# A change to a kernel

A Trainium2 kernel in raw Bass. Each change is traced through the code before it is run; then its result is given, and at the end why.

## The inputs

From the reference program:

~~~python
kernel_name = 'mk_xattn_ffn_d1_seqx_r2_c2380f'
_drawn_inputs = setup_inputs
def setup_inputs(seed: int=0):
    np.random.seed(seed)
    _w = jnp.asarray
    def _rec_inputs():
        import jax
        import jax.numpy as jnp
        _rk = jax.random.key(seed)
        x = -0.0003929 + 0.9999 * jax.random.normal(jax.random.fold_in(_rk, 1), (8, 512, 2048), jnp.float32)
        _lenS = 512 - jax.random.randint(jax.random.fold_in(_rk, 7), (8,), 0, max(1, 512 // 4) + 1, jnp.int32)
        _lenS2 = 512 - jax.random.randint(jax.random.fold_in(_rk, 8), (8,), 0, max(1, 512 // 4) + 1, jnp.int32)
        _ctx_4096P = jax.random.normal(jax.random.fold_in(_rk, 11), (8, 16, 2048), jnp.float32)
        _ctx_4096c = jax.random.dirichlet(jax.random.fold_in(_rk, 511), 0.3 * jnp.ones((16,), jnp.float32), (8, 512))
        _ctx_4096t = jnp.einsum('bsk,bkd->bsd', _ctx_4096c, _ctx_4096P)
        _ctx_4096t = _ctx_4096t * jax.lax.rsqrt(jnp.mean(jnp.square(_ctx_4096t)) + 1e-12) * 0.953939
        ctx_4096 = 2.81802e-05 + 1.00001 * (_ctx_4096t + 0.3 * jax.random.normal(jax.random.fold_in(_rk, 611), (8, 512, 2048), jnp.float32))
        return (x, ctx_4096)
    x, ctx_4096 = _rec_inputs()
    def _L0_xattn_setup():
        import jax, jax.numpy as jnp
        import numpy as np
        EMB_DIM = 256
        HEADS = 8
        key = jax.random.key(seed)
        kq, kk, kv = jax.random.split(key, 3)
        B, C, N = (8, EMB_DIM, 2048)
        q = jax.random.normal(kq, (B, C, N), dtype=jnp.float32)
        k = jax.random.normal(kk, (B, C, N), dtype=jnp.float32)
        v = jax.random.normal(kv, (B, C, N), dtype=jnp.float32)
        return {'q': q, 'k': k, 'v': v}
    _L0_xattn_all = _L0_xattn_setup()
    _L0_xattn_in = {k: v for k, v in _L0_xattn_all.items() if k in ()}
    del _L0_xattn_all
    def _L0_ffn_setup():
        import jax, jax.numpy as jnp
        import numpy as np
        LORA_SCALE = 16.0 / jnp.sqrt(16.0)
        TOP_K = 2
        key = jax.random.key(seed)
        k1, k2, k3, k4 = jax.random.split(key, 4)
        B_, S, D, O, E, R = (4, 1024, 2048, 2048, 4, 16)
        x = jax.random.normal(k1, (B_, S, D), dtype=jnp.float32)
        router_w = jax.random.normal(k2, (E, D), dtype=jnp.float32) * 0.02
        A = jax.random.normal(k3, (E, R, D), dtype=jnp.float32) * 0.02
        B = jax.random.normal(k4, (O,), dtype=jnp.float32)
        B = jax.random.normal(k4, (E, O, R), dtype=jnp.float32) * 0.02
        return {'x': x, 'router_w': router_w, 'A': A, 'B': B}
    _L0_ffn_all = _L0_ffn_setup()
    _L0_ffn_in = {k: v for k, v in _L0_ffn_all.items() if k in ('router_w', 'A', 'B')}
    del _L0_ffn_all
    return {'x': x, 'ctx_4096': ctx_4096, 'L0_ffn_router_w': _L0_ffn_in['router_w'], 'L0_ffn_A': _L0_ffn_in['A'], 'L0_ffn_B': _L0_ffn_in['B']}
def setup_inputs(seed=0):
    import zlib
    import numpy as np
    out = dict(_drawn_inputs(seed))
    spreads = {}
    factors = {}
    for name, (base, spread) in spreads.items():
        noise = np.random.default_rng([zlib.crc32(name.encode()), seed]).standard_normal(out[name].shape)
        drawn = base * np.exp(spread * noise) if base else spread * noise
        out[name] = jnp.asarray(drawn.astype(out[name].dtype))
    for name, factor in factors.items():
        out[name] = (out[name] * factor).astype(out[name].dtype)
    return out
~~~

## The kernel

This version passes the check below. Parts that the changes do not touch are left out, as marked.

~~~python
from contextlib import ExitStack
import concourse.bass as bass
from concourse import mybir
P = 128
ALU = mybir.AluOpType
ACT = mybir.ActivationFunctionType
AX = mybir.AxisListType
F32 = mybir.dt.float32
F32R = mybir.dt.float32r
BF16 = mybir.dt.bfloat16
EPS = 1e-5
LORA_SCALE = 4.0
G = 4
CH = 4
NCH = G * CH
DH = 64
E = 4
R = 16
ER = E * R
NQ = ER + E + 1
COL_SUM = ER + E
COL_SQ = 72
COL_BEATS = 74
COL_RANK = COL_BEATS + 2 * E * E
COL_GREC = COL_RANK + E
COL_GSCALE = COL_GREC + 2
COL_MID = COL_GSCALE + 2
VW = P + 2
C_IDENT = 0
C_ONES = P
C_ORDER = 2 * P
C_HALF = 2 * P + 2 * E * E
C_WIDTH = C_HALF + 2
def after(eng, sem, value):
    if value > 0:
        eng.wait_ge(sem, value)
def xattn_lora_moe_kernel(nc, x, xt, ctxt, wt, bt, consts, out):
    N = x.shape[-1]
    NT = x.shape[0] * x.shape[1] // P
    NP = NT // 2
    W = N // G
# ... lines 42 to 44 left out
    FIRST = -10
    LAST = 4 * NT + 20
    with ExitStack() as stack:
        def sb(name, shape, dt=F32):
            return stack.enter_context(nc.sbuf_tensor(name, shape, dt))
        def bank(name, shape=(P, 512)):
            return stack.enter_context(nc.psum_tensor(name, list(shape), F32))
        def sem(name):
            return stack.enter_context(nc.semaphore(name))
        ctx_sb = sb("ctx_sb", [P, 4, NCH // 2, VW, 2])
        ek_sb = sb("ek_sb", [P, 2, NCH, P])
        x_sb = sb("x_sb", [P, 4, N])
        y_sb = sb("y_sb", [P, 8, NCH, P])
        attnT = sb("attnT", [P, 4, W])
        sq_a = sb("sq_a", [P, 2, H2])
# ... lines 60 to 62 left out
        max_n = sb("max_n", [P, 2, P])
# ... lines 64 to 67 left out
        rz = sb("rz", [P, 2])
        bn_parts = sb("bn_parts", [P, 4, G, 6])
        bn_out = sb("bn_out", [P, 4, 2])
# ... lines 71 to 79 left out
        var2e = sb("var2e", [P, 2])
        rstd2 = sb("rstd2", [P, 2])
        logits = sb("logits", [P, 2, E])
        lmax = sb("lmax", [P, 2])
        below_max = sb("below_max", [P, 2, E])
        beats_m = sb("beats_m", [P, 2, E, 2 * E])
        gexp = sb("gexp", [P, 2, E])
        gsel = sb("gsel", [P, 2, E])
        gsum = sb("gsum", [P, 2])
        gates = sb("gates", [P, 2, E])
        mid = sb("mid", [P, 2, 2 * ER])
        midT = sb("midT", [P, 2, 2 * P], F32R)
        cst = sb("cst", [P, C_WIDTH])
        w_sb = sb("w_sb", [P, NCH, NQ])
        w_mean = sb("w_mean", [P, ER + E])
        b_hi = sb("b_hi", [P, N], F32R)
        b_lo = sb("b_lo", [P, N], F32R)
        ident = cst[:, C_IDENT:C_IDENT + P]
        ones = cst[:, C_ONES:C_ONES + P]
        order_mask = cst[:, C_ORDER:C_ORDER + 2 * E * E]
        minus_half = cst[:, C_HALF:C_HALF + 1]
        b_rows = sq_a[:].rearrange("p h n -> p (h n)")
        kv_ps = [bank("kv_ps0"), bank("kv_ps1")]
        raw_ps = [bank("raw_ps0", (P, 2, 256)), bank("raw_ps1", (P, 2, 256))]
        num_ps = bank("num_ps", (P, 2, 512))
        delta_ps = bank("delta_ps", (P, 2, 512))
        max_ps = delta_ps[:, 0, 0:P]
        ctx_landed = [sem(f"ctx_landed{i}") for i in range(4)]
        x_landed = [sem(f"x_landed{i}") for i in range(4)]
        y_landed = [sem(f"y_landed{i}") for i in range(8)]
        out_stored = [sem(f"out_stored{i}") for i in range(8)]
        last_stored = sem("last_stored")
        cst_landed = sem("cst_landed")
        w_landed = sem("w_landed")
        b_landed = sem("b_landed")
        maxT_done = sem("maxT_done")
        kmaxT_done = sem("kmaxT_done")
        kv_done = sem("kv_done")
        num_done = sem("num_done")
        raw_done = sem("raw_done")
        sq_done = sem("sq_done")
        sq_folded = sem("sq_folded")
        sq_summed = sem("sq_summed")
# ... lines 123 to 136 left out
        b_hi_made = sem("b_hi_made")
        max_made = sem("max_made")
        kmax_made = sem("kmax_made")
        bn_parts_made = sem("bn_parts_made")
        bn_made = sem("bn_made")
# ... lines 142 to 144 left out
        rz_made = sem("rz_made")
# ... lines 146 to 148 left out
        b_lo_made = sem("b_lo_made")
# ... lines 150 to 152 left out
        logits_made = sem("logits_made")
        lmax_made = sem("lmax_made")
# ... lines 155 to 159 left out
        gsum_made = sem("gsum_made")
        grec_made = sem("grec_made")
        gscale_made = sem("gscale_made")
# ... lines 163 to 172 left out
        rstd2_made = sem("rstd2_made")
        def tile_at(q, offset):
            t, g = divmod(q - offset, 4)
            return (t, g) if 0 <= t < NT else (None, g)
        def tile_in(q, offset):
            t, g = divmod(q - offset, 4)
            return t if g == 0 and 0 <= t < NT else None
        def pair_in(q, offset):
            p, r = divmod(q - offset, 8)
            return p if r == 0 and 0 <= p < NP else None
        def delta_at(q):
            p, i = divmod(q - 22, 8)
            return (p, i) if 0 <= p < NP else (None, i)
        def adds_until(q):
            return max(0, min((q - 22) // 2, 4 * NP))
        def chunks(g):
            return slice(g * CH, (g + 1) * CH)
        def cols(g):
            return slice(g * W, (g + 1) * W)
        def pair_slots(p):
            return slice(2 * (p % 4), 2 * (p % 4) + 2)
        block = stack.enter_context(nc.Block())
        @block.sync
        def _(sp):
            PIECES = 2
            CP = NCH // 2 // PIECES
            XW = N // PIECES
            YC = NCH // PIECES
            def load_ctx(t, k):
                c = slice(k * CP, (k + 1) * CP)
                sp.dma_start(ctx_sb[:, t % 4, c, :, :].rearrange("p a c b -> p a (c b)"),
                             ctxt[t][:, c, :, :].rearrange("p a c b -> p a (c b)")).then_inc(ctx_landed[t % 4], 16)
            def load_x(t, k):
                c = slice(k * XW, (k + 1) * XW)
                sp.dma_start(x_sb[:, t % 4, c], x_rows[t * P:(t + 1) * P, c]).then_inc(x_landed[t % 4], 16)
            def load_y(t, k):
                c = slice(k * YC, (k + 1) * YC)
                sp.dma_start(y_sb[:, t % 8, c, :], xt[t][:, c, :]).then_inc(y_landed[t % 8], 16)
            def store(t, k):
                c = slice(k * YC, (k + 1) * YC)
                sp.dma_start(out[t, :, c, :].rearrange("p j c -> p (j c)"),
                             y_sb[:, t % 8, c, :].rearrange("p j c -> p (j c)")).then_inc(out_stored[t % 8], 16)
            def store_last(i):
                c = slice(4 * i, 4 * i + 4)
                sp.dma_start(out[NT - 2:NT, :, c, :].rearrange("t p j c -> p t (j c)"),
                             y_sb[:, pair_slots(NP - 1), c, :].rearrange("p t j c -> p t (j c)")
                             ).then_inc(last_stored, 16)
            def whole(load, t):
                for k in range(PIECES):
                    load(t, k)
            def quarters_done(q, offset):
                return min(q - offset + 1, 4 * NT)
            sp.dma_start(cst[:], consts).then_inc(cst_landed, 16)
            whole(load_ctx, 0)
            whole(load_x, 0)
            whole(load_ctx, 1)
            sp.dma_start(w_sb[:], wt).then_inc(w_landed, 16)
            whole(load_x, 1)
            whole(load_ctx, 2)
            whole(load_y, 0)
            sp.dma_start(b_rows, bt).then_inc(b_landed, 16)
            whole(load_y, 1)
            whole(load_x, 2)
            whole(load_ctx, 3)
            STEP = 4 // PIECES
            for q in range(0, 4 * NT + 28, STEP):
                last = q + STEP - 1
                p, r = divmod(q - 26, 8)
                if 0 <= p < NP - 1:
                    t, k = 2 * p + r // STEP % 2, r // (2 * STEP)
                    after(sp, raw_done, quarters_done(q - 1, 8))
                    sp.wait_ge(out_made, 4 * p + 4 // PIECES * (k + 1))
                    store(t, k)
                t, r = divmod(q + 10, 4)
                if 3 <= t < NT:
                    after(sp, num_done, 4 * (t - 4) + r + STEP)
                    load_x(t, r // STEP)
                t, r = divmod(q, 4)
                if 2 <= t < NT:
                    after(sp, raw_done, quarters_done(q, 8))
                    if t >= 8:
                        sp.wait_ge(out_stored[t % 8], 16 * PIECES * (t // 8))
                    load_y(t, r // STEP)
                t, r = divmod(q + 16, 4)
                if t < NT:
                    sp.wait_ge(kv_done, 4 * (t - 4) + r + STEP)
                    load_ctx(t, r // STEP)
            for i in range(4):
                sp.wait_ge(out_made, 4 * (NP - 1) + i + 1)
                store_last(i)
            for k in range(8):
                uses = len(range(k, NT - 2, 8))
                sp.wait_ge(out_stored[k], 16 * PIECES * uses)
            sp.wait_ge(last_stored, 16 * 4)
        @block.gpsimd
        def _(pool):
            def shift(t, g):
                if t is None:
                    return
                if g == 0:
                    pool.wait_ge(row_made, t + 1)
                after(pool, kv_done, 4 * (t - 2) + g + 1)
                pool.tensor_tensor(ek_sb[:, t % 2, chunks(g), :].rearrange("p (a b) c -> p a b c", b=2),
                                   ctx_sb[:, t % 4, 2 * g:2 * g + 2, 1:P + 1, :].rearrange("p a c b -> p a b c"),
                                   kmax_row[:, t % 2, :].unsqueeze(1).unsqueeze(1).to_broadcast([P, 2, 2, P]),
                                   ALU.subtract).then_inc(shifted, 1)
            def add_x(t, g):
                if t is None:
                    return
                if g == 0:
                    pool.wait_ge(y_landed[t % 8], 32 * (t // 8 + 1))
                pool.wait_ge(attn_made, 4 * t + g + 1)
                y = y_sb[:, t % 8, chunks(g), :].rearrange("p j c -> p (j c)")
                pool.tensor_tensor(y, attnT[:, g, :], y, ALU.add).then_inc(x1_made, 1)
            def root1(t):
                if t is None:
                    return
                i = t % 4
                pool.wait_ge(var1e_made, t + 1)
                pool.tensor_tensor(rstd1[:, i:i + 1], var1e[:, i:i + 1], minus_half, ALU.pow).then_inc(rstd1_made, 1)
            def root2(p):
                if p is None:
                    return
                pool.wait_ge(negmean2_made, p + 1)
                pool.tensor_tensor(mean_sq[:], negmean2[:], negmean2[:], ALU.mult).then_inc(mean_sq_made, 1)
                pool.wait_ge(ex2_made, p + 1)
                pool.wait_ge(mean_sq_made, p + 1)
                pool.tensor_tensor(var2e[:], ex2[:], mean_sq[:], ALU.subtract).then_inc(var2e_made, 1)
                pool.wait_ge(var2e_made, p + 1)
                pool.tensor_tensor(rstd2[:], var2e[:], minus_half.to_broadcast([P, 2]),
                                   ALU.pow).then_inc(rstd2_made, 1)
            pool.memset(kv_sb[:], 0.0).then_inc(kv_zeroed, 1)
            pool.wait_ge(kv_zeroed, 1)
            for h in range(2):
                den = h * (DH + 1) + DH
                pool.memset(kv_sb[h * DH:(h + 1) * DH, :, den:den + 1], 1.0).then_inc(kv_ones_made, 1)
                pool.wait_ge(kv_ones_made, h + 1)
            pool.wait_ge(cst_landed, 16)
            for q in range(FIRST, LAST + 1, 2):
                root1(tile_in(q, 2))
                root2(pair_in(q, 18))
                for k in range(2):
                    shift(*tile_at(q + k, -2))
                    add_x(*tile_at(q + k, 6))
        @block.tensor
        def _(pe):
            def turn_max(t):
                if t is None:
                    return
                pe.wait_ge(max_made, 2 * t + 2)
                after(pe, out_made, adds_until(4 * t - 4))
                pe.transpose(max_ps, max_n[:, t % 2, :], ident).then_inc(maxT_done, 1)
            def spread_kmax(t):
                if t is None:
                    return
                pe.wait_ge(kmax_made, t + 1)
                after(pe, kv_copied, 2 * t - 2)
                pe.transpose(kv_ps[t % 2][:, P:2 * P], kmax[:, t % 2:t % 2 + 1].to_broadcast([P, P]),
                             ident).then_inc(kmaxT_done, 1)
            def kv(t, g):
                if t is None:
                    return
                if g == 0:
# ... lines 336 to 339 left out
                for j in range(g * CH, (g + 1) * CH):
                    for h in range(2):
                        d = slice(h * DH, (h + 1) * DH)
                        v = slice(h * (DH + 1), (h + 1) * (DH + 1))
                        mm = pe.matmul(kv_ps[t % 2][d, h:h + DH + 1], ek_sb[:, t % 2, j, d],
# ... lines 345 to 389 left out
            def sum_squares(t):
                if t is None:
                    return
                p, odd = divmod(t, 2)
                pe.wait_ge(sq_summed, t + 1)
                pe.matmul(raw_ps[p % 2][:, odd, COL_SQ:COL_SQ + 2], sq_sum[:, t % 2, :], ones[:, 0:2],
                          start=False, stop=True, skip_group_check=True).then_inc(sq_done, 1)
            def turn_mid(p):
                if p is None:
                    return
                pe.wait_ge(mid_made, 2 * p + 2)
                for d in range(2):
                    pe.transpose(raw_ps[p % 2][:, d, COL_MID:COL_MID + P], mid[:, d, :], ident).then_inc(midT_done, 1)
            def delta(p, i):
                if p is None:
                    return
                if i == 0:
                    pe.wait_ge(lo_made, p + 1)
                    if p == 0:
                        pe.wait_ge(b_hi_made, 1)
                        pe.wait_ge(b_lo_made, 4)
                if i % 2 == 0:
                    after(pe, out_made, 4 * p + i // 2)
# ... lines 413 to 419 left out
            def sum_w():
                pe.wait_ge(w_landed, 16)
                for j in range(NCH):
                    mm = pe.matmul(raw_ps[1][:, 0, 0:NQ], ones, w_sb[:, j, :], start=(j == 0), stop=(j == NCH - 1))
                mm.then_inc(w_summed, 1)
# ... lines 425 to 444 left out
        def _(act):
            def spread_row(t):
                if not 0 <= t < NT:
                    return
                act.wait_ge(kmaxT_done, t + 1)
                after(act, shifted, 4 * (t - 1))
                act.activation(kmax_row[:, t % 2, :], kv_ps[t % 2][:, P:2 * P], ACT.Copy).then_inc(row_made, 1)
            def sum_x(t):
                if not 0 <= t < NT or t % 2 == 0:
                    return
                act.wait_ge(x_landed[t % 4], 32 * (t // 4 + 1))
                after(act, x_squared, t // 2)
                act.activation(junk[:], x_sb[:, t % 4, :], ACT.Copy,
                               accum_out=x_sum[:, t % 4:t % 4 + 1]).then_inc(x_summed, 1)
            def square_x(t):
                if not 0 <= t < NT or t % 2 == 0:
                    return
                act.wait_ge(negmean1_made, t // 2 + 1)
                act.activation(junk[:], x_sb[:, t % 4, :], ACT.Square, bias=negmean1[:, t % 4:t % 4 + 1],
                               accum_out=x_sq[:, t % 4:t % 4 + 1]).then_inc(x_squared, 1)
            def keys(t, h):
                if not 0 <= t < NT:
                    return
                act.wait_ge(shifted, 4 * t + 2 * h + 2)
                k = ek_sb[:, t % 2, 8 * h:8 * h + 8, :].rearrange("p j c -> p (j c)")
                act.activation(k, k, ACT.Exp).then_inc(ek_made, 1)
            def queries(t, h):
                if not 0 <= t < NT:
                    return
                act.wait_ge(nbias1_made, t + 1)
                half = x_sb[:, t % 4, h * H2:(h + 1) * H2]
                act.activation(half, half, ACT.Exp, bias=nbias1[:, t % 4:t % 4 + 1],
                               scale=rstd1[:, t % 4:t % 4 + 1]).then_inc(q_made, 1)
            def square_x1(t, h):
                if not 0 <= t < NT:
                    return
                act.wait_ge(x1_made, 4 * t + 2 * h + 2)
                after(act, sq_folded, t if h else t - 1)
                if t == 0 and h == 0:
                    act.wait_ge(b_lo_made, 4)
                to = sq_b[:] if h else sq_a[:, t % 2, :]
                act.activation(to, y_sb[:, t % 8, 8 * h:8 * h + 8, :].rearrange("p j c -> p (j c)"),
                               ACT.Square).then_inc(sq_made, 1)
            def copy_kv(t):
                if not 0 <= t < NT:
                    return
                act.wait_ge(rz_made, 2 * t + 2)
                after(act, num_done, 4 * (t - 1))
                if t == 0:
                    act.wait_ge(kv_ones_made, 2)
                for h in range(2):
                    d = slice(h * DH, (h + 1) * DH)
                    act.activation(kv_sb[d, t % 2, h * (DH + 1):h * (DH + 1) + DH], kv_ps[t % 2][d, 1:DH + 1], ACT.Copy,
                                   scale=rz[d, t % 2:t % 2 + 1]).then_inc(kv_copied, 1)
            def copy_squares(t):
                if not 0 <= t < NT:
                    return
                act.wait_ge(sq_folded, t + 1)
                after(act, sq_done, t - 1)
                act.activation(sq_sum[:, t % 2, :], kv_ps[(t + 1) % 2][:, 2 * P:3 * P], ACT.Copy,
                               scale=1.0 / 32.0).then_inc(sq_summed, 1)
            def gate_exp(p):
                if p is None:
                    return
                act.wait_ge(rstd2_made, p + 1)
                act.wait_ge(below_made, p + 1)
                for d in range(2):
                    act.activation(gexp[:, d, :], below_max[:, d, :], ACT.Exp,
                                   scale=rstd2[:, d:d + 1]).then_inc(gexp_made, 1)
            def mid_high(p):
                if p is None:
                    return
                act.wait_ge(midT_done, 2 * p + 2)
                after(act, delta_done, 8 * (p - 1))
                act.activation(midT[:, p % 2, :].rearrange("p (d c) -> p d c", d=2),
                               raw_ps[p % 2][:, :, COL_MID:COL_MID + P], ACT.Copy).then_inc(hi_made, 1)
            act.wait_ge(cst_landed, 16)
            act.activation(junk[:, 0:P], ident, ACT.Exp).then_inc(tables_loaded, 1)
            act.wait_ge(tables_loaded, 1)
            for q in range(FIRST, LAST + 1, 2):
                T = q // 4
                if q % 4 == 0:
# ... lines 527 to 529 left out
                    spread_row(T + 1)
                    mid_high(pair_in(q, 20))
                    square_x1(T - 2, 0)
                    queries(T - 1, 0)
                    sum_x(T + 1)
                else:
                    keys(T, 1)
                    square_x1(T - 2, 1)
                    gate_exp(pair_in(q, 18))
                    queries(T - 1, 1)
                    square_x(T + 1)
                if q == 4:
                    act.wait_ge(w_summed, 1)
                    act.activation(w_mean[:], raw_ps[1][:, 0, 0:ER + E], ACT.Copy,
                                   scale=1.0 / N).then_inc(w_mean_made, 1)
                if q == 2:
                    act.wait_ge(b_landed, 16)
                    act.activation(b_hi[:], b_rows, ACT.Copy).then_inc(b_hi_made, 1)
        @block.vector
        def _(dve):
            def max_part(t, g):
                if t is None:
                    return
                if g == 0:
                    dve.wait_ge(ctx_landed[t % 4], 32 * (t // 4 + 1))
                    after(dve, maxT_done, t - 1)
                c = slice(g * 32, g * 32 + DH)
                dve.tensor_reduce(max_n[:, t % 2, c],
                                  ctx_sb[:, t % 4, :, 1 + g * 32:1 + DH + g * 32, :].rearrange("p a c b -> p c a b"),
                                  AX.XY, ALU.max).then_inc(max_made, 1)
            def max_whole(t):
                if t is None:
                    return
                dve.wait_ge(maxT_done, t + 1)
                after(dve, kmaxT_done, t - 1)
                dve.tensor_reduce(kmax[:, t % 2:t % 2 + 1], max_ps, AX.X, ALU.max).then_inc(kmax_made, 1)
            def bn_part(t, g):
                if t is None or t % 2:
                    return
                if g == 0:
                    dve.wait_ge(x_landed[t % 4], 32 * (t // 4 + 1))
                dve.bn_stats(bn_parts[:, t % 4, g, :], x_sb[:, t % 4, cols(g)]).then_inc(bn_parts_made, 1)
            def ln1_mean(t):
                if t is None or t % 2 == 0:
                    return
                dve.wait_ge(x_summed, t // 2 + 1)
                dve.tensor_scalar(negmean1[:, t % 4:t % 4 + 1], x_sum[:, t % 4:t % 4 + 1], -1.0 / N, None,
                                  ALU.mult).then_inc(negmean1_made, 1)
            def ln1_var(t):
                if t is None:
                    return
                i = t % 4
                if t % 2:
                    dve.wait_ge(x_squared, t // 2 + 1)
                    dve.tensor_scalar(var1e[:, i:i + 1], x_sq[:, i:i + 1], 1.0 / N, EPS, ALU.mult,
                                      ALU.add).then_inc(var1e_made, 1)
                else:
                    dve.wait_ge(bn_parts_made, 2 * t + 4)
                    dve.bn_aggr(bn_out[:, i, :], bn_parts[:, i, :, :].rearrange("p g s -> p (g s)")).then_inc(bn_made, 1)
                    dve.wait_ge(bn_made, t // 2 + 1)
                    dve.tensor_scalar(var1e[:, i:i + 1], bn_out[:, i, 1:2], EPS, None, ALU.add).then_inc(var1e_made, 1)
            def ln1_bias(t):
                if t is None:
                    return
                i = t % 4
                dve.wait_ge(rstd1_made, t + 1)
                if t % 2:
                    dve.tensor_scalar(nbias1[:, i:i + 1], negmean1[:, i:i + 1], rstd1[:, i:i + 1], None,
                                      ALU.mult).then_inc(nbias1_made, 1)
                else:
                    dve.tensor_scalar(nbias1[:, i:i + 1], bn_out[:, i, 0:1], rstd1[:, i:i + 1], -1.0, ALU.mult,
                                      ALU.mult).then_inc(nbias1_made, 1)
            def kv_recip(t):
                if t is None:
                    return
                dve.wait_ge(kv_done, 4 * t + 4)
                after(dve, kv_copied, 2 * t - 2)
                for h in range(2):
                    d = slice(h * DH, (h + 1) * DH)
                    den = h * (DH + 1)
                    dve.reciprocal(rz[d, t % 2:t % 2 + 1], kv_ps[t % 2][d, den:den + 1]).then_inc(rz_made, 1)
            heads = num_ps[:, :, 0:4 * (DH + 1)].rearrange("p b (k w) -> p b k w", w=DH + 1)
            def normalise(t, g):
                if t is None:
                    return
                dve.wait_ge(num_done, 4 * t + g + 1)
                dve.reciprocal(rden[:], heads[:, :, :, DH]).then_inc(rden_made, 1)
                dve.wait_ge(rden_made, 4 * t + g + 1)
                after(dve, x1_made, 4 * (t - 1) + g + 1)
                dve.tensor_tensor(attnT[:, g, :].rearrange("p (b k d) -> p b k d", b=2, d=DH),
                                  heads[:, :, :, 0:DH], rden[:].unsqueeze(3).to_broadcast([P, 2, CH, DH]),
                                  ALU.mult).then_inc(attn_made, 1)
            def add_delta(p, i):
                if p is None:
                    return
                dve.wait_ge(delta_done, 8 * p + i + 2)
                y = y_sb[:, pair_slots(p), 2 * i:2 * i + 4, :]
                dve.tensor_tensor(y, delta_ps[:].rearrange("p b (j t c) -> p t (b j) c", j=2, t=2), y,
                                  ALU.add).then_inc(out_made, 1)
            def gate_centre(p):
                raw = raw_ps[p % 2]
                dve.wait_ge(raw_done, 8 * p + 8)
                dve.wait_ge(sq_done, 2 * p + 2)
                dve.tensor_scalar(negmean2[:], raw[:, :, COL_SUM], -1.0 / N, None, ALU.mult).then_inc(negmean2_made, 1)
                dve.tensor_scalar(ex2[:], raw[:, :, COL_SQ], 1.0 / N, EPS, ALU.mult, ALU.add).then_inc(ex2_made, 1)
            def gate_logits(p):
                lg = raw_ps[p % 2][:, :, ER:ER + E]
                dve.wait_ge(raw_done, 8 * p + 8)
                dve.tensor_copy(logits[:], lg).then_inc(logits_made, 1)
                dve.tensor_reduce(lmax[:], lg, AX.X, ALU.max).then_inc(lmax_made, 1)
            def gate_below(p):
                dve.wait_ge(lmax_made, p + 1)
                dve.tensor_tensor(below_max[:], raw_ps[p % 2][:, :, ER:ER + E],
                                  lmax[:].unsqueeze(2).to_broadcast([P, 2, E]), ALU.subtract).then_inc(below_made, 1)
            def centre_weights():
                dve.wait_ge(w_mean_made, 1)
                w = w_sb[:, :, 0:ER + E]
                dve.tensor_tensor(w, w, w_mean[:].unsqueeze(1).to_broadcast([P, NCH, ER + E]),
                                  ALU.subtract).then_inc(w_centred, 1)
            def beats(p):
                return raw_ps[p % 2][:, :, COL_BEATS:COL_BEATS + 2 * E * E].rearrange("p t (i j) -> p t i j", i=E)
            def gate_beats(p, part):
                dve.wait_ge(logits_made, p + 1)
                them = raw_ps[p % 2][:, :, ER:ER + E].unsqueeze(2).to_broadcast([P, 2, E, E])
                it = logits[:].unsqueeze(3).to_broadcast([P, 2, E, E])
                dve.tensor_tensor(beats(p)[:, :, :, part * E:(part + 1) * E], them, it,
                                  ALU.is_ge if part else ALU.is_gt).then_inc(beats_made, 1)
            def gate_mask(p):
                dve.wait_ge(beats_made, 2 * p + 2)
                dve.tensor_tensor(beats_m[:].rearrange("p t i j -> p t (i j)"),
                                  raw_ps[p % 2][:, :, COL_BEATS:COL_BEATS + 2 * E * E],
                                  order_mask.unsqueeze(1).to_broadcast([P, 2, 2 * E * E]),
                                  ALU.mult).then_inc(beats_masked, 1)
            def rank(p):
                return raw_ps[p % 2][:, :, COL_RANK:COL_RANK + E]
            def gate_rank(p):
                dve.wait_ge(beats_masked, p + 1)
                dve.tensor_reduce(rank(p), beats_m[:], AX.X, ALU.add).then_inc(rank_made, 1)
            def gate_select(p):
                dve.wait_ge(rank_made, p + 1)
                dve.wait_ge(gexp_made, 2 * p + 2)
                dve.scalar_tensor_tensor(out=gsel[:], in0=rank(p), scalar=2.0, in1=gexp[:], op0=ALU.is_lt,
                                         op1=ALU.mult).then_inc(gsel_made, 1)
            def gate_sum(p):
                dve.wait_ge(gsel_made, p + 1)
                dve.tensor_reduce(gsum[:], gsel[:], AX.X, ALU.add).then_inc(gsum_made, 1)
            def gate_scale(p):
                grec = raw_ps[p % 2][:, :, COL_GREC]
                gscale = raw_ps[p % 2][:, :, COL_GSCALE]
                dve.wait_ge(gsum_made, p + 1)
                dve.reciprocal(grec, gsum[:]).then_inc(grec_made, 1)
                dve.wait_ge(grec_made, p + 1)
                dve.scalar_tensor_tensor(out=gscale, in0=grec, scalar=LORA_SCALE, in1=rstd2[:], op0=ALU.mult,
                                         op1=ALU.mult).then_inc(gscale_made, 1)
                dve.wait_ge(gscale_made, p + 1)
                dve.tensor_tensor(gates[:], gscale.unsqueeze(2).to_broadcast([P, 2, E]), gsel[:],
                                  ALU.mult).then_inc(gates_made, 1)
            def gate_mid(p):
                dve.wait_ge(gates_made, p + 1)
                after(dve, midT_done, 2 * p)
                for d in range(2):
                    dve.tensor_tensor(
                        mid[:, d, :].rearrange("p (k e r) -> p k e r", k=2, e=E),
                        raw_ps[p % 2][:, d, 0:ER].rearrange("p (e r) -> p e r", e=E).unsqueeze(1)
                        .to_broadcast([P, 2, E, R]),
                        gates[:, d, :].unsqueeze(1).unsqueeze(3).to_broadcast([P, 2, E, R]),
                        ALU.mult).then_inc(mid_made, 1)
            def mid_low(p):
                if p is None:
                    return
                dve.wait_ge(hi_made, p + 1)
                rows = slice(ER, 2 * ER)
                low = midT[rows, p % 2, :].rearrange("p (d c) -> p d c", d=2)
                dve.tensor_tensor(low, raw_ps[p % 2][rows, :, COL_MID:COL_MID + P], low.bitcast(F32),
                                  ALU.subtract).then_inc(lo_made, 1)
            for q in range(FIRST, LAST + 1, 2):
                a, b = pair_in(q, 16), pair_in(q, 18)
                kv_recip(tile_in(q, 4))
                max_whole(tile_in(q, -4))
                ln1_mean(tile_in(q, -2))
                normalise(*tile_at(q, 6))
                add_delta(*delta_at(q))
                normalise(*tile_at(q + 1, 6))
                mid_low(pair_in(q, 20))
                if a is not None:
                    gate_centre(a)
                if b is not None:
                    gate_rank(b)
                max_part(*tile_at(q, -8))
                if a is not None:
                    gate_logits(a)
                    gate_below(a)
                    gate_beats(a, 0)
                    gate_beats(a, 1)
                    gate_mask(a)
                if b is not None:
                    gate_select(b)
                    gate_sum(b)
                    gate_scale(b)
                    gate_mid(b)
                for k in range(2):
                    bn_part(*tile_at(q + k, -4))
                ln1_var(tile_in(q, 0))
                ln1_bias(tile_in(q, 2))
                if q == 6:
                    centre_weights()
                if q == 4:
                    dve.wait_ge(b_hi_made, 1)
                    for g in range(4):
                        dve.tensor_tensor(b_lo[:, cols(g)], b_rows[:, cols(g)], b_hi[:, cols(g)].bitcast(F32),
                                          ALU.subtract).then_inc(b_lo_made, 1)
_INS = ["x", "ctx_4096", "L0_ffn_router_w", "L0_ffn_A", "L0_ffn_B"]
def _layout(x, ctx, router_w, A, B):
    import numpy as np
    nb, c, n = x.shape
    nt = nb * c // P
    def turned(a):
        return np.asarray(a).reshape(nt, P, NCH, P).transpose(0, 3, 2, 1)
    ctxt = np.ones((nt, P, NCH // 2, VW, 2), np.float32)
    ctxt[..., 1:P + 1, :] = turned(ctx).reshape(nt, P, NCH // 2, 2, P).transpose(0, 1, 2, 4, 3)
    wt = np.ones((P, NCH, NQ), np.float32)
    wt[..., 0:ER] = np.asarray(A).reshape(ER, NCH, P).transpose(2, 1, 0)
    wt[..., ER:ER + E] = np.asarray(router_w).reshape(E, NCH, P).transpose(2, 1, 0)
    b = np.asarray(B).transpose(0, 2, 1).reshape(ER, n)
    bt = np.concatenate([b, b], axis=0)
    consts = np.zeros((P, C_WIDTH), np.float32)
    consts[:, C_IDENT:C_IDENT + P] = np.eye(P, dtype=np.float32)
# ... lines 757 to 764 left out
def kernel(**inputs):
# ... lines 766 to 772 left out
    for name, a in laid.items():
        a = np.ascontiguousarray(a)
        arrays[f"in_{name}_dram"] = a
        args.append(nc.dram_tensor(f"in_{name}_dram", a.shape, _mybir.dt.from_np(a.dtype), kind="ExternalInput").ap())
    shape = laid["xt"].shape
    args.append(nc.dram_tensor("out_0_dram", shape, _mybir.dt.float32, kind="ExternalOutput").ap())
# ... lines 779 to 783 left out
~~~

## The check

Each version is built for the chip and then run in the instruction-level simulator with its race detector on. The run must end, and the outputs must be finite and agree with the reference within bounds. A version can fail by a data race, a semaphore race, a deadlock, NaN or inf, wrong values, a read of memory that it has not written, or a refusal by the build. The simulator fills memory that was never written with NaN and refuses most reads of bytes that still belong to an earlier tile.

## Change 1, to the kernel above

~~~diff
--- before.py
+++ after.py
@@ -98,7 +98,7 @@
         ones = cst[:, C_ONES:C_ONES + P]
         order_mask = cst[:, C_ORDER:C_ORDER + 2 * E * E]
         minus_half = cst[:, C_HALF:C_HALF + 1]
-        b_rows = sq_a[:].rearrange("p h n -> p (h n)")
+        b_rows = y_sb[:, 7, :, :].rearrange("p j c -> p (j c)")
         kv_ps = [bank("kv_ps0"), bank("kv_ps1")]
         raw_ps = [bank("raw_ps0", (P, 2, 256)), bank("raw_ps1", (P, 2, 256))]
         num_ps = bank("num_ps", (P, 2, 512))
@@ -226,14 +226,14 @@
             whole(load_ctx, 0)
             whole(load_x, 0)
             whole(load_ctx, 1)
-            sp.dma_start(w_sb[:], wt).then_inc(w_landed, 16)
             whole(load_x, 1)
             whole(load_ctx, 2)
+            sp.dma_start(w_sb[:], wt).then_inc(w_landed, 16)
             whole(load_y, 0)
-            sp.dma_start(b_rows, bt).then_inc(b_landed, 16)
-            whole(load_y, 1)
             whole(load_x, 2)
             whole(load_ctx, 3)
+            whole(load_y, 1)
+            sp.dma_start(b_rows, bt).then_inc(b_landed, 16)
             STEP = 4 // PIECES
             for q in range(0, 4 * NT + 28, STEP):
                 last = q + STEP - 1
@@ -250,6 +250,8 @@
                 t, r = divmod(q, 4)
                 if 2 <= t < NT:
                     after(sp, raw_done, quarters_done(q, 8))
+                    if t == 7:
+                        sp.wait_ge(b_lo_made, 4)
                     if t >= 8:
                         sp.wait_ge(out_stored[t % 8], 16 * PIECES * (t // 8))
                     load_y(t, r // STEP)
@@ -309,17 +311,18 @@
                 pool.wait_ge(kv_ones_made, h + 1)
             pool.wait_ge(cst_landed, 16)
             for q in range(FIRST, LAST + 1, 2):
+                shift(*tile_at(q, -2))
+                add_x(*tile_at(q, 6))
+                root2(pair_in(q, 18))
+                shift(*tile_at(q + 1, -2))
                 root1(tile_in(q, 2))
-                root2(pair_in(q, 18))
-                for k in range(2):
-                    shift(*tile_at(q + k, -2))
-                    add_x(*tile_at(q + k, 6))
+                add_x(*tile_at(q + 1, 6))
         @block.tensor
         def _(pe):
             def turn_max(t):
                 if t is None:
                     return
-                pe.wait_ge(max_made, 2 * t + 2)
+                pe.wait_ge(max_made, 4 * t + 4)
                 after(pe, out_made, adds_until(4 * t - 4))
                 pe.transpose(max_ps, max_n[:, t % 2, :], ident).then_inc(maxT_done, 1)
             def spread_kmax(t):
@@ -480,8 +483,6 @@
                     return
                 act.wait_ge(x1_made, 4 * t + 2 * h + 2)
                 after(act, sq_folded, t if h else t - 1)
-                if t == 0 and h == 0:
-                    act.wait_ge(b_lo_made, 4)
                 to = sq_b[:] if h else sq_a[:, t % 2, :]
                 act.activation(to, y_sb[:, t % 8, 8 * h:8 * h + 8, :].rearrange("p j c -> p (j c)"),
                                ACT.Square).then_inc(sq_made, 1)
@@ -542,21 +543,21 @@
                     act.wait_ge(w_summed, 1)
                     act.activation(w_mean[:], raw_ps[1][:, 0, 0:ER + E], ACT.Copy,
                                    scale=1.0 / N).then_inc(w_mean_made, 1)
-                if q == 2:
+                if q == 8:
                     act.wait_ge(b_landed, 16)
                     act.activation(b_hi[:], b_rows, ACT.Copy).then_inc(b_hi_made, 1)
         @block.vector
         def _(dve):
-            def max_part(t, g):
+            def max_part(t, g, width=P // 4):
                 if t is None:
                     return
                 if g == 0:
                     dve.wait_ge(ctx_landed[t % 4], 32 * (t // 4 + 1))
                     after(dve, maxT_done, t - 1)
-                c = slice(g * 32, g * 32 + DH)
-                dve.tensor_reduce(max_n[:, t % 2, c],
-                                  ctx_sb[:, t % 4, :, 1 + g * 32:1 + DH + g * 32, :].rearrange("p a c b -> p c a b"),
-                                  AX.XY, ALU.max).then_inc(max_made, 1)
+                at = g * P // 4
+                dve.tensor_reduce(max_n[:, t % 2, at:at + width],
+                                  ctx_sb[:, t % 4, :, 1 + at:1 + at + width, :].rearrange("p a c b -> p c a b"),
+                                  AX.XY, ALU.max).then_inc(max_made, width // 32)
             def max_whole(t):
                 if t is None:
                     return
@@ -575,6 +576,12 @@
                 dve.wait_ge(x_summed, t // 2 + 1)
                 dve.tensor_scalar(negmean1[:, t % 4:t % 4 + 1], x_sum[:, t % 4:t % 4 + 1], -1.0 / N, None,
                                   ALU.mult).then_inc(negmean1_made, 1)
+            def ln1_aggr(t):
+                if t is None or t % 2:
+                    return
+                dve.wait_ge(bn_parts_made, 2 * t + 4)
+                dve.bn_aggr(bn_out[:, t % 4, :],
+                            bn_parts[:, t % 4, :, :].rearrange("p g s -> p (g s)")).then_inc(bn_made, 1)
             def ln1_var(t):
                 if t is None:
                     return
@@ -584,8 +591,6 @@
                     dve.tensor_scalar(var1e[:, i:i + 1], x_sq[:, i:i + 1], 1.0 / N, EPS, ALU.mult,
                                       ALU.add).then_inc(var1e_made, 1)
                 else:
-                    dve.wait_ge(bn_parts_made, 2 * t + 4)
-                    dve.bn_aggr(bn_out[:, i, :], bn_parts[:, i, :, :].rearrange("p g s -> p (g s)")).then_inc(bn_made, 1)
                     dve.wait_ge(bn_made, t // 2 + 1)
                     dve.tensor_scalar(var1e[:, i:i + 1], bn_out[:, i, 1:2], EPS, None, ALU.add).then_inc(var1e_made, 1)
             def ln1_bias(t):
@@ -599,21 +604,23 @@
                 else:
                     dve.tensor_scalar(nbias1[:, i:i + 1], bn_out[:, i, 0:1], rstd1[:, i:i + 1], -1.0, ALU.mult,
                                       ALU.mult).then_inc(nbias1_made, 1)
-            def kv_recip(t):
+            def kv_recip(t, h):
                 if t is None:
                     return
                 dve.wait_ge(kv_done, 4 * t + 4)
                 after(dve, kv_copied, 2 * t - 2)
-                for h in range(2):
-                    d = slice(h * DH, (h + 1) * DH)
-                    den = h * (DH + 1)
-                    dve.reciprocal(rz[d, t % 2:t % 2 + 1], kv_ps[t % 2][d, den:den + 1]).then_inc(rz_made, 1)
+                d = slice(h * DH, (h + 1) * DH)
+                den = h * (DH + 1)
+                dve.reciprocal(rz[d, t % 2:t % 2 + 1], kv_ps[t % 2][d, den:den + 1]).then_inc(rz_made, 1)
             heads = num_ps[:, :, 0:4 * (DH + 1)].rearrange("p b (k w) -> p b k w", w=DH + 1)
-            def normalise(t, g):
+            def invert(t, g):
                 if t is None:
                     return
                 dve.wait_ge(num_done, 4 * t + g + 1)
                 dve.reciprocal(rden[:], heads[:, :, :, DH]).then_inc(rden_made, 1)
+            def normalise(t, g):
+                if t is None:
+                    return
                 dve.wait_ge(rden_made, 4 * t + g + 1)
                 after(dve, x1_made, 4 * (t - 1) + g + 1)
                 dve.tensor_tensor(attnT[:, g, :].rearrange("p (b k d) -> p b k d", b=2, d=DH),
@@ -633,10 +640,10 @@
                 dve.tensor_scalar(negmean2[:], raw[:, :, COL_SUM], -1.0 / N, None, ALU.mult).then_inc(negmean2_made, 1)
                 dve.tensor_scalar(ex2[:], raw[:, :, COL_SQ], 1.0 / N, EPS, ALU.mult, ALU.add).then_inc(ex2_made, 1)
             def gate_logits(p):
-                lg = raw_ps[p % 2][:, :, ER:ER + E]
                 dve.wait_ge(raw_done, 8 * p + 8)
-                dve.tensor_copy(logits[:], lg).then_inc(logits_made, 1)
-                dve.tensor_reduce(lmax[:], lg, AX.X, ALU.max).then_inc(lmax_made, 1)
+                dve.tensor_copy(logits[:], raw_ps[p % 2][:, :, ER:ER + E]).then_inc(logits_made, 1)
+            def gate_max(p):
+                dve.tensor_reduce(lmax[:], raw_ps[p % 2][:, :, ER:ER + E], AX.X, ALU.max).then_inc(lmax_made, 1)
             def gate_below(p):
                 dve.wait_ge(lmax_made, p + 1)
                 dve.tensor_tensor(below_max[:], raw_ps[p % 2][:, :, ER:ER + E],
@@ -673,14 +680,16 @@
             def gate_sum(p):
                 dve.wait_ge(gsel_made, p + 1)
                 dve.tensor_reduce(gsum[:], gsel[:], AX.X, ALU.add).then_inc(gsum_made, 1)
+            def gate_recip(p):
+                dve.wait_ge(gsum_made, p + 1)
+                dve.reciprocal(raw_ps[p % 2][:, :, COL_GREC], gsum[:]).then_inc(grec_made, 1)
             def gate_scale(p):
-                grec = raw_ps[p % 2][:, :, COL_GREC]
+                dve.wait_ge(grec_made, p + 1)
+                dve.scalar_tensor_tensor(out=raw_ps[p % 2][:, :, COL_GSCALE], in0=raw_ps[p % 2][:, :, COL_GREC],
+                                         scalar=LORA_SCALE, in1=rstd2[:], op0=ALU.mult,
+                                         op1=ALU.mult).then_inc(gscale_made, 1)
+            def gate_gates(p):
                 gscale = raw_ps[p % 2][:, :, COL_GSCALE]
-                dve.wait_ge(gsum_made, p + 1)
-                dve.reciprocal(grec, gsum[:]).then_inc(grec_made, 1)
-                dve.wait_ge(grec_made, p + 1)
-                dve.scalar_tensor_tensor(out=gscale, in0=grec, scalar=LORA_SCALE, in1=rstd2[:], op0=ALU.mult,
-                                         op1=ALU.mult).then_inc(gscale_made, 1)
                 dve.wait_ge(gscale_made, p + 1)
                 dve.tensor_tensor(gates[:], gscale.unsqueeze(2).to_broadcast([P, 2, E]), gsel[:],
                                   ALU.mult).then_inc(gates_made, 1)
@@ -703,39 +712,56 @@
                 dve.tensor_tensor(low, raw_ps[p % 2][rows, :, COL_MID:COL_MID + P], low.bitcast(F32),
                                   ALU.subtract).then_inc(lo_made, 1)
             for q in range(FIRST, LAST + 1, 2):
-                a, b = pair_in(q, 16), pair_in(q, 18)
-                kv_recip(tile_in(q, 4))
+                a, b, c = pair_in(q, 16), pair_in(q, 18), pair_in(q, 20)
+                kv_recip(tile_in(q, 4), 0)
+                if c is not None:
+                    gate_gates(c)
+                kv_recip(tile_in(q, 4), 1)
+                if c is not None:
+                    gate_mid(c)
                 max_whole(tile_in(q, -4))
+                invert(*tile_at(q, 6))
+                if a is not None:
+                    gate_logits(a)
+                if b is not None:
+                    gate_rank(b)
+                ln1_bias(tile_in(q, 4))
+                normalise(*tile_at(q, 6))
+                if a is not None:
+                    gate_max(a)
+                add_delta(*delta_at(q))
+                invert(*tile_at(q + 1, 6))
+                if a is not None:
+                    gate_below(a)
+                if b is not None:
+                    gate_select(b)
                 ln1_mean(tile_in(q, -2))
-                normalise(*tile_at(q, 6))
-                add_delta(*delta_at(q))
                 normalise(*tile_at(q + 1, 6))
-                mid_low(pair_in(q, 20))
+                mid_low(c)
+                ln1_aggr(tile_in(q, 0))
                 if a is not None:
                     gate_centre(a)
-                if b is not None:
-                    gate_rank(b)
-                max_part(*tile_at(q, -8))
-                if a is not None:
-                    gate_logits(a)
-                    gate_below(a)
                     gate_beats(a, 0)
                     gate_beats(a, 1)
+                if b is not None:
+                    gate_sum(b)
+                    max_part(*tile_at(q, -8))
+                    gate_recip(b)
+                    max_part(*tile_at(q + 1, -8))
+                    gate_scale(b)
+                else:
+                    max_part(*tile_at(q, -8), P // 2)
+                if a is not None:
                     gate_mask(a)
-                if b is not None:
-                    gate_select(b)
-                    gate_sum(b)
-                    gate_scale(b)
-                    gate_mid(b)
                 for k in range(2):
                     bn_part(*tile_at(q + k, -4))
                 ln1_var(tile_in(q, 0))
-                ln1_bias(tile_in(q, 2))
                 if q == 6:
                     centre_weights()
-                if q == 4:
-                    dve.wait_ge(b_hi_made, 1)
-                    for g in range(4):
+                if q in (10, 12):
+                    if q == 10:
+                        dve.wait_ge(b_hi_made, 1)
+                    for g in (q - 10, q - 9):
                         dve.tensor_tensor(b_lo[:, cols(g)], b_rows[:, cols(g)], b_hi[:, cols(g)].bitcast(F32),
                                           ALU.subtract).then_inc(b_lo_made, 1)
 _INS = ["x", "ctx_4096", "L0_ffn_router_w", "L0_ffn_A", "L0_ffn_B"]
~~~

### Trace

1. The hunks, in order.
- `b_rows` moves from `sq_a` to `y_sb[:, 7]`.
- SP prologue loads are reordered; `b_landed` comes last.
- SP waits `b_lo_made >= 4` before `load_y` of t = 7.
- The Pool loop interleaves `shift`, `add_x`, `root2`, `root1`.
- `turn_max` waits `max_made >= 4t+4`.
- `square_x1` loses its `b_lo_made` wait.
- The `b_hi` copy moves from q = 2 to q = 8.
- `max_part` takes `width` and increments by `width // 32`.
- `ln1_aggr`, `kv_recip(t, h)`, `invert`, `gate_max`, `gate_recip`, `gate_gates` are split out.
- The DVE loop is reordered: `gate_gates` and `gate_mid` use `c = pair_in(q, 20)`, `ln1_bias` moves to offset 4, `b_lo` to q = 10 and 12.

The deciding PE lines (loop order, `delta`, `numerator`, `project`, `fold_squares`) and ACT lines 527 to 529 are left out.

2. Is `b_rows` safe in slot 7? NT = 8·512/128 = 32. `y_sb[:, 7]` is 16·128 = 2048 fp32, equal to N. The DMA writes it; ACT reads after `b_landed >= 16`; DVE reads after `b_hi_made >= 1`. The next writer is `load_y(7, k)` at SP q = 28 and 30, behind `b_lo_made >= 4`. q = 10 gives g = 0, 1 and q = 12 gives g = 2, 3: four increments. Nothing in DVE q ≤ 12 needs tile 7 of y. `sq_a` no longer holds B, so the wait dropped from `square_x1` guards nothing.

3. Do the `max_made` counts match? With b None, one call of width 64: g = 0 covers 0:64, g = 2 covers 64:128, 2 each. b is set at q = 18, 26, …: q = 18 gives `tile_at(18, -8)` = (6, 2) and (6, 3), columns 64:96 and 96:128, 1 each. Every tile totals 4, matching `4t+4`. At the last pair, q = 138, t = 36 is None and both calls return.

4. Pool reorder. `root1(t)` at q = 4t+2 waits `var1e_made >= t+1`, made at DVE q = 4t. `ln1_bias(t)` now waits `rstd1_made` at DVE q = 4t+4, and `queries(T - 1, 0)` at ACT q = 4t+4 takes it in the same step, both downstream only. `root2(p)` at q = 8p+18 needs `gate_centre` from DVE q = 8p+16. No cycle arises here.

5. `invert` and `normalise` share `rden`. The read keeps `rden_made >= 4t+g+1`. The next `invert` overwrites `rden` after a `normalise` on the same engine with only PE's `num_done` wait. The old code had the same write-after-read in one function; `num_ps` is a single buffer, and the numerator's wait is left out, so this stays open on unprinted lines. `gate_max` follows `gate_logits`, whose `raw_done >= 8p+8` wait is earlier in the DVE stream. `gate_gates` waits `gscale_made`, `gate_scale` waits `grec_made`, `gate_recip` waits `gsum_made`: each read has its wait.

6. The moved `gate_mid` and `mid_low` in one step. For p = 0, c = 0 at q = 20. DVE order at q = 20:
- `kv_recip(4, 0)` waits `kv_done >= 20`;
- `gate_gates(0)`, `kv_recip(4, 1)`, `gate_mid(0)` raise `mid_made` to 2;
- `max_whole(6)` waits `maxT_done >= 7`;
- `invert(3, 2)` waits `num_done >= 15`; `normalise(3, 2)`;
- `add_delta`: `delta_at(20)` gives p = −1, nothing;
- `invert(3, 3)` waits `num_done >= 16`; `normalise(3, 3)`;
- `mid_low(0)` waits `hi_made >= 1`.

`hi_made` needs ACT `mid_high(0)`, which waits `midT_done >= 2`, from PE `turn_mid(0)`, which waits `mid_made >= 2`. Before the change `mid_made` reached 2 at the end of DVE q = 18. Now it comes one step later.

7. Can that delay close a cycle? A cycle needs something ahead of `gate_mid(0)` in the DVE stream to depend on work PE issues after `turn_mid(0)`. `mid_high` sits at ACT q = 20, so the printed chain puts `turn_mid(0)` between DVE q = 18 and ACT q = 20 in the old schedule. The new items ahead of `gate_mid(0)` are the rest of q = 18 and `kv_recip(4, 0)` and `kv_recip(4, 1)`, both with `kv_done >= 20` and `kv_copied >= 6`. `kv(4, 3)` needs `keys(4, 1)`, at ACT q = 18 (T = 4), which needs `shifted >= 20`, from Pool `shift(4, 3)` at q+1 = 17. So `kv(4, 3)` can run no earlier than step 18, the same window as `turn_mid(0)`. If PE issues `turn_mid(0)` before `kv(4, 3)`, PE waits on `mid_made`, DVE waits on `kv_done`, and nothing moves. If `kv(4, 3)` comes first, no cycle exists. That order is on lines left out. The old DVE step began with `kv_recip`, and the new code keeps `gate_mid` directly behind it, so only this one pair matters.

8. ACT side of the same delay. `mid_high(0)` at ACT q = 20 precedes `square_x1(3, 0)` and `queries(4, 0)`. Ahead of `gate_mid(0)`, DVE needs from ACT only `kv_copied >= 6` (tile 2) and `gexp_made` from q = 18. `copy_kv(4)` waits `rz_made >= 10`, given before `gate_mid`. ACT does not hold DVE back.

9. PSUM banks around `raw_ps[0]` (2·256 fp32 = one bank). At q = 20 DVE reads it in `gate_gates` and `gate_mid`; `turn_mid` writes it only after `mid_made >= 2`, so after both reads complete. ACT reads after `midT_done`, and `mid_low` after `hi_made`. Pair 2 reuses the bank from tile 4, whose `add_x` begins at Pool q = 22; the guard in `project` is left out. `gate_gates` reads `gsel`, next written by `gate_select(1)` at q = 26. `gate_mid(p)` keeps `midT_done >= 2p` for `mid`.

10. `gate_centre(a)` writes `negmean2` and `ex2`, read by Pool `root2(p−1)`. `gate_select(p−1)` waited `gexp_made`, which waited `rstd2_made`, the end of `root2`; that precedes in the DVE stream. `root2(p)` rewrites `rstd2` after `negmean2_made >= p+1`, raised on completion of a DVE instruction issued after `gate_scale(p−1)` and its `gscale_made` wait in `gate_gates`. `delta(0, 0)` needs `b_hi_made` (ACT q = 8) and `b_lo_made >= 4` (DVE q = 12), both long before q = 22.

11. `b_hi` at ACT q = 8 waits `b_landed`, issued in the SP prologue with no wait ahead of it. `ln1_aggr(t)` waits `bn_parts_made >= 2t+4`: t = 0 gives 4, t = 30 gives 64 = 16 even tiles · 4. `ln1_var` keeps `bn_made`. All operands keep their engines, with one PSUM input per DVE instruction.

12. Weighing. The printed lines show no fault certain on every schedule: counts for `max_made`, `b_lo_made`, `rz_made` and `rden_made` agree, and slot 7 is closed by `sp.wait_ge(b_lo_made, 4)`. The riskiest item is the later `gate_mid`, ordered against PE by `pe.wait_ge(mid_made, 2 * p + 2)`; it would hang only if PE issues `turn_mid` ahead of the last `kv` quarter, which the printed lines do not show. A deadlock is the main alternative, a race on `rden` a lesser one. The forecast is a pass.

Verdict before the run: it passes the check (chance of passing: 58 in 100).

### Result

The version failed with a data race.

~~~text
PsumBankConflict: PSUM bank conflict (core 0): DVE READ(raw_ps0) and the earlier PE WRITE(raw_ps0) both use PSUM bank 2, partitions 0-31, and nothing orders them: the earlier instruction is PE instruction #337 and engine DVE is only synchronized with PE instructions through #336.
Prior Instruction I-1820 :  PE Matmult wait:S[sq_summed]>=2 out=[dt.float32@raw_ps0_set+328:[[512, 128], [1, 2]]] in=[dt.float32@cst_set+128:[[290, 128], [1, 2]], dt.float32@sq_sum_set+128:[[256, 128], [1, 128]]] start_tensor_calc=False stop_tensor_calc=True tile_size=(128, 128) tile_position=(0, 0)  update:S[sq_done]++1
Current Instruction I-7213 : DVE TensorCopy wait:S[raw_done]>=8 out=[dt.float32@logits_set:[[8, 128], [1, 8]]] in=[dt.float32@raw_ps0_set+64:[[512, 128], [256, 2], [1, 4]]]  update:S[logits_made]++1
~~~

## Trying a fix

DVE instruction I-7213 is the `tensor_copy` of `gate_logits(0)`: it reads `raw_ps0` behind `raw_done >= 8`, and DVE is synchronized with PE only through #336. PE #337, the `sum_squares(1)` matmul, writes column `COL_SQ` of the second half after `sq_summed >= 2`, in the same bank and partitions. Disjoint columns do not help. Before the change `gate_centre(p)` ran first, and its `sq_done >= 2p+2` covered the logits reads as well. The new DVE loop places `gate_logits`, `gate_max` and `gate_below` ahead of `gate_centre`, so all three lose that cover; step 5 of the trace counted only `raw_done`. The repair has to supply `sq_done >= 2p+2` before the first read. Placed in `gate_logits`, it covers the two later readers by engine order and keeps the new interleaving.

~~~diff
--- before.py
+++ after.py
@@ -642,4 +642,5 @@
             def gate_logits(p):
                 dve.wait_ge(raw_done, 8 * p + 8)
+                dve.wait_ge(sq_done, 2 * p + 2)
                 dve.tensor_copy(logits[:], raw_ps[p % 2][:, :, ER:ER + E]).then_inc(logits_made, 1)
             def gate_max(p):
~~~

For p = 0 the wait asks for 2, which `sum_squares(1)` supplies, so every early logits read follows both square sums. The new risk is a deadlock, since the wait now stands before `normalise` and `ln1_bias`. PE #337 directly follows the covered #336, and `copy_squares` likely precedes `queries` on ACT, so neither should need those later DVE items. Left-out PE order around `delta` and the later `gate_mid` remain the smaller doubts. A pass is likely. Chance of passing: 82 in 100.

The patched version passed the check.

The run confirms that the added wait orders the logits reads after both `sum_squares` matmuls and brings no deadlock in the simulator; the patched version was not run on a chip. It cures the fault and keeps the reordering. Its price is ordering: `ln1_bias`, `normalise` and `add_delta` of that step now stand behind `sq_done`. Calling `gate_logits` and its followers after `gate_centre` would also do. The forecast's place for `copy_squares` is a guess at left-out lines.

## Why change 1 failed

The rule comes from the Trainium skill, "PSUM — Partial Sum Buffer", and the message agrees with it: two engines in one bank and quadrant collide even on disjoint columns, so the guard goes by bank. A chip is harmed only when the two accesses overlap in time: the run then ends with status 1004, and the colliding reads can return wrong logits.

The trace in hindsight. Step 5 stopped short: "`gate_max` follows `gate_logits`, whose `raw_done >= 8p+8` wait is earlier in the DVE stream." That sentence is true, but it was taken as enough. Step 1 never listed the move of `gate_logits` ahead of `gate_centre`. Step 9 examined the DVE reads of `raw_ps[0]` at q = 20 only, not q = 16, and left `sum_squares` out of its writers.

Step 12's forecast of a pass was wrong: printed lines show three reads moved ahead of the only printed DVE wait on `sq_done` for this pair. That `raw_done` does not cover the matmul depends on PE lines left out, and the message shows it.

Step 8's "only" was also false, without effect on the result: `ln1_mean(5)` at DVE q = 18 waits `x_summed >= 3`, raised by `sum_x(5)` at ACT q = 16. Step 6's list for q = 20 left out `ln1_bias(4)`, which waits `rstd1_made >= 5`. The counts in steps 2, 3 and 11 hold. The later `gate_mid`, suspected of a deadlock, and the `rden` overwrite stand unchanged in the patched version, and its simulator run met neither fault.

To carry over. When a reorder moves a PSUM read or write in an engine's stream, list every other engine's access to the same bank and quadrant, whatever the columns, and check that each is still ordered before or after the moved access. A wait in a neighbouring function, now placed later, may have been the only guard.
